# A change to a kernel

A Trainium2 kernel in raw Bass. Each change is traced through the code before it is run; then its result is given, and at the end why.

## The inputs

The reference program's inputs, by name, type and shape:

~~~text
x: float32 [100000, 32]
src: int32 [25000]
dst: int32 [25000]
edge_attr_16: float32 [25000, 16]
edge_weight: float32 [25000]
L0_gnn_kernel: float32 [16, 1024]
L0_gnn_bias: float32 [1024]
L1_gnn_W1: float32 [64, 32]
L1_gnn_b1: float32 [32]
L1_gnn_gamma1: float32 [32]
L1_gnn_beta1: float32 [32]
L1_gnn_W2: float32 [32, 32]
L1_gnn_b2: float32 [32]
L1_gnn_gamma2: float32 [32]
L1_gnn_beta2: float32 [32]
L3_gnn_beta: float32 [1]
L3_gnn_W1: float32 [32, 64]
L3_gnn_b1: float32 [64]
L3_gnn_W2: float32 [64, 32]
L3_gnn_b2: float32 [32]
~~~

## The kernel

This version passes the check below. Parts that the changes do not touch are left out, as marked.

~~~python
import concourse.bass as bass
from concourse import mybir
from contextlib import ExitStack
FP32 = mybir.dt.float32
I32 = mybir.dt.int32
ALU = mybir.AluOpType
ACT = mybir.ActivationFunctionType
AX = mybir.AxisListType
P = 128
D = 32
BOND = 16
H2 = 2 * D
LN_EPS = 1e-05
BN_EPS = 1e-05
MSG_EPS = 1e-07
BIG = 1e38
NOWHERE = 1 << 20
def gnn(nc, x, src, dst, attr, weight, bond_k, bond_b, w1a, b1a, g1a, be1a, w1b, b1b, g1b, be1b,
        beta3, w3a, b3a, w3b, b3b, out):
    NODES = x.shape[0]
    EDGES = src.shape[0]
    TILES = -(-EDGES // (P * 4)) * 4
    SLOTS = P * TILES
    QUADS = TILES // 4
    FULL_P = EDGES // TILES
    REST = EDGES - FULL_P * TILES
    assert FULL_P == P - 1 and 0 < REST < TILES
    SORT_C = 256
    SORT_N = P * SORT_C
    ID_BITS = SORT_N.bit_length() - 1
    HALF = NODES // 2
    LIFT = 1 << (23 - ID_BITS)
    CH = 4
    CT = TILES // CH
    ROW = 20
    LAST_N = -(-NODES // P) * P
    XROWS = 71
    XCH = (NODES // P) // XROWS
    assert XCH * XROWS == NODES // P
    XLEFT = NODES - P * XCH * XROWS
    LOOP = 8
    LOOPS = QUADS // LOOP
    assert LOOPS * LOOP == QUADS - 1
    ctx = ExitStack()
    with ctx:
        def sb(name, shape, dt=FP32):
            return ctx.enter_context(nc.sbuf_tensor(name, shape, dt))
        def pb(name, shape, dt=FP32):
            return ctx.enter_context(nc.psum_tensor(name, shape, dt))
        def sem(name):
            return ctx.enter_context(nc.semaphore(name))
        def dram(name, shape, dt=FP32):
            return nc.dram_tensor(name, shape, dt, kind="Internal").ap()
        sorted_keys = dram("sorted_keys", (SORT_N + 2,))
        edge_rows = dram("edge_rows", (SLOTS, ROW))
        last_slot = dram("last_slot", (LAST_N, 1), I32)
        tables = [dram(f"table{n}", (SLOTS, D)) for n in range(5)]
        x_src = sb("x_src", [P, TILES, D])
        x_dst = sb("x_dst", [P, TILES, D])
        buf_a = sb("buf_a", [P, TILES, D])
        buf_b = sb("buf_b", [P, TILES, D])
        buf_c = sb("buf_c", [P, TILES, D])
        rows = sb("rows", [P, TILES, ROW])
        rows_i = rows[:, :, :].bitcast(I32)
        packed = buf_a[:, :, :].rearrange("p t d -> p (t d)")[:, 0:TILES * ROW].rearrange(
            "p (t r) -> p t r", r=ROW)
        packed_i = packed.bitcast(I32)
        attr_in = buf_b[:, :, 0:BOND]
        key_a = sb("key_a", [P, SORT_C])
        key_b = sb("key_b", [P, SORT_C])
        key_i = sb("key_i", [P, SORT_C], I32)
        key_t = sb("key_t", [P, SORT_C], I32)
# ... lines 73 to 76 left out
        COL_LEVELS = SORT_C.bit_length() - 2
        PART_LEVELS = ID_BITS - COL_LEVELS - 1
        PART_TURNS = P.bit_length() - 1
        sign_col = sb("sign_col", [P, COL_LEVELS, SORT_C])
        sign_part = sb("sign_part", [P, PART_LEVELS])
        zero1 = sb("zero1", [1, 1])
        key_here = sb("key_here", [P, TILES])
        key_prev = sb("key_prev", [P, TILES])
        key_next = sb("key_next", [P, TILES])
        row_index = sb("row_index", [P, TILES], I32)
        src_index = sb("src_index", [P, TILES], I32)
        dst_index = sb("dst_index", [P, TILES], I32)
        tail_index = sb("tail_index", [P, TILES], I32)
        slot_id = sb("slot_id", [P, TILES], I32)
        dst_last = sb("dst_last", [P, TILES], I32)
        weight_s = sb("weight_s", [P, TILES])
        goes_on = sb("goes_on", [P, TILES])
        goes_on_neg = sb("goes_on_neg", [P, TILES])
        not_tail = sb("not_tail", [P, TILES])
# ... lines 96 to 105 left out
        mean = sb("mean", [P, TILES])
        var = sb("var", [P, TILES])
        eps_c = sb("eps_c", [P, 1])
        ident = sb("ident", [P, P])
        ones = sb("ones", [P, P])
# ... lines 111 to 130 left out
        w_t = [sb(f"w_t{n}", [P, 2, P]) for n in range(2)]
        r_t = [sb(f"r_t{n}", [P, 2, P]) for n in range(2)]
        prod = sb("prod", [P, 2, BOND * D])
        x_ring = [sb(f"x_ring{n}", [P, XROWS * D]) for n in range(2)]
        ps_t = [pb(f"ps_t{n}", [P, 4, P]) for n in range(2)]
        ps_u = [pb(f"ps_u{n}", [P, 2, BOND * D]) for n in range(2)]
        ps_o = [pb(f"ps_o{n}", [P, 4, P]) for n in range(2)]
# ... lines 138 to 161 left out
        iotas = sem("iotas")
        ident_made = sem("ident_made")
        keys_blank = sem("keys_blank")
        src_in = sem("src_in")
        edges_blank = sem("edges_blank")
        edges_in = sem("edges_in")
        packed_done = sem("packed_done")
        rows_stored = sem("rows_stored")
        weights_in = sem("weights_in")
        blocks_blank = sem("blocks_blank")
        dve_step = sem("dve_step")
        bond_step = sem("bond_step")
        to_pe = sem("to_pe")
        from_pe = sem("from_pe")
        sorted_done = sem("sorted_done")
        sorted_stored = sem("sorted_stored")
        keys_back = sem("keys_back")
        src_known = sem("src_known")
        last_blank = sem("last_blank")
        last_filled = sem("last_filled")
        x_blank = sem("x_blank")
        got_rows = sem("got_rows")
        dst_known = sem("dst_known")
        got_dst = [sem(f"got_dst{c}") for c in range(CH)]
        got_xs = sem("got_xs")
        last_written = sem("last_written")
        got_last = sem("got_last")
        state_made = sem("state_made")
        state_stored = sem("state_stored")
        centred = sem("centred")
# ... lines 192 to 199 left out
        lin_used = sem("lin_used")
# ... lines 201 to 204 left out
        x_loaded = [sem(f"x_loaded{n}") for n in range(2)]
        x_added = sem("x_added")
        x_stored = [sem(f"x_stored{n}") for n in range(2)]
        out_rows = sem("out_rows")
        final_made = sem("final_made")
        block = ctx.enter_context(nc.Block())
        STEPS = 5
        STATES = 5
        def first_then_second(eng, first, second):
            if eng is None:
                for q in range(QUADS + 1):
                    if q < QUADS:
                        first(q, q % 2)
                    if q and (q % LOOP or q == QUADS):
                        second(q - 1, (q - 1) % 2)
                    elif q:
                        second(q - 1, (q - 1) % 2)
                return
            with eng.Fori(0, LOOPS) as i:
                for j in range(LOOP + 1):
                    if j < LOOP:
                        first(i * LOOP + j, j % 2)
                    if j:
                        second(i * LOOP + j - 1, (j - 1) % 2)
            first(QUADS - 1, (QUADS - 1) % 2)
            second(QUADS - 1, (QUADS - 1) % 2)
        def quad(buf, q):
            return buf[:, bass.ds(q * 4, 4), :].rearrange("p t d -> p (t d)")
        def chunk(buf, c):
            return buf[:, c * CT:(c + 1) * CT]
        def bcast(a, n):
            return a.unsqueeze(len(a.shape)).to_broadcast(list(a.shape) + [n])
        NORMS = [(buf_a, buf_b, var[:, :], D), (buf_a, buf_c, var[:, :], D), (buf_b, buf_c, var[:, :], D),
# ... lines 238 to 240 left out
        def _(sp):
            def by_edge(to, of):
                full = FULL_P * TILES
                yield sp.dma_start(to[0:FULL_P, 0:TILES], of[0:full].rearrange("(p t) k -> p t k", t=TILES))
                yield sp.dma_start(to[FULL_P:P, 0:REST], of[full:EDGES].unsqueeze(0))
            sp.wait_ge(keys_blank, 1)
            for load in by_edge(key_i[:, :].unsqueeze(2), src.unsqueeze(1)):
                load.then_inc(src_in, 16)
            sp.wait_ge(edges_blank, 1)
            for to, of in ((attr_in, attr), (key_prev[:, :].unsqueeze(2), weight.unsqueeze(1)),
                           (dst_index[:, :].unsqueeze(2), dst.unsqueeze(1))):
                for load in by_edge(to, of):
                    load.then_inc(edges_in, 16)
            sp.wait_ge(last_blank, 1)
            sp.dma_start(last_slot[:, 0].rearrange("(p t) -> p t", p=P),
                         buf_c[:, :, :].bitcast(I32).rearrange("p t d -> p (t d)")[:, 0:LAST_N // P])\
                .then_inc(last_filled, 16)
            sp.wait_ge(packed_done, 1)
            sp.dma_start(edge_rows.rearrange("(p t) r -> p t r", p=P), packed).then_inc(rows_stored, 16)
            sp.dma_start(sorted_keys[0:1].unsqueeze(0), zero1[:, :]).then_inc(sorted_stored, 16)
            sp.wait_ge(sorted_done, 1)
            sp.dma_start(sorted_keys[1:1 + SORT_N].rearrange("(p t) -> p t", p=P), key_sorted[:, :])\
                .then_inc(sorted_stored, 16)
            sp.wait_ge(sorted_stored, 32)
            for to, off in ((key_here, 1), (key_prev, 0), (key_next, 2)):
                sp.dma_start(to[:, :], sorted_keys[off:off + SLOTS].rearrange("(p t) -> p t", p=P))\
                    .then_inc(keys_back, 16)
            for n, buf in enumerate((x_src, x_src, buf_c, buf_c, x_src)):
                sp.wait_ge(state_made, n + 1)
                sp.dma_start(tables[n].rearrange("(p t) d -> p t d", p=P), buf[:, :, :])\
                    .then_inc(state_stored, 16)
            sp.wait_ge(state_stored, 16 * STATES)
        @block.scalar
        def _(act):
# ... lines 275 to 277 left out
            def x_rows(t, c):
                return t[0:P * XCH * XROWS, :].rearrange("(p c r) d -> c p (r d)", c=XCH, r=XROWS)[c]
            def load(c):
                if c >= 2:
                    act.wait_ge(x_stored[c % 2], 16 * (c // 2))
                act.dma_start(x_ring[c % 2][:, :], x_rows(x, c)).then_inc(x_loaded[c % 2], 16)
            load(0)
            for c in range(XCH):
                if c + 1 < XCH:
                    load(c + 1)
                act.wait_ge(x_added, c + 1)
                act.dma_start(x_rows(out, c), x_ring[c % 2][:, :]).then_inc(x_stored[c % 2], 16)
            left = x_ring[XCH % 2][0:XLEFT, 0:D]
            act.wait_ge(x_stored[XCH % 2], 16 * (XCH // 2))
            act.dma_start(left, x[P * XCH * XROWS:NODES, :]).then_inc(x_loaded[XCH % 2], 16)
            act.wait_ge(x_added, XCH + 1)
            act.dma_start(out[P * XCH * XROWS:NODES, :], left).then_inc(x_stored[XCH % 2], 16)
            def norm(k):
                of, to, root, count = NORMS[k]
                for c in range(CH):
                    act.wait_ge(centred, k * CH + c + 1)
                    act.activation(chunk(to, c), chunk(of, c), ACT.Square).then_inc(squared, 1)
                act.wait_ge(root_ready, k + 1)
                act.activation(root, root, ACT.Sqrt, bias=eps_c[:, :], scale=1.0 / count).then_inc(rooted, 1)
# ... lines 302 to 313 left out
            def hidden(q, s):
                act.wait_ge(hid_mm, q + 1)
                act.wait_ge(lin_mm, 3 * QUADS + q + 1)
                act.activation(r_t[s][:, :, :], ps_u[s][:, :, 0:P], ACT.Relu, bias=b3a_c[:, :])\
                    .then_inc(hid_done, 1)
            act.sem_inc(copied, 2)
            act.sem_inc(hid_done, 2)
            norm(0)
            first_then_second(act, copy_turned(0, 1), lambda q, s: None)
# ... lines 323 to 334 left out
        def _(gp):
            gp.iota(edge_id[:, 0:TILES], pattern=[[1, TILES]], base=0, channel_multiplier=TILES)\
                .then_inc(iotas, 1)
            gp.iota(edge_id[:, TILES:SORT_C], pattern=[[1, SORT_C - TILES]], base=SLOTS,
                    channel_multiplier=SORT_C - TILES).then_inc(iotas, 1)
            gp.iota(slot_id[:, :], pattern=[[1, TILES]], base=0, channel_multiplier=TILES).then_inc(iotas, 1)
            gp.iota(col_i[:, :], pattern=[[1, SORT_C]], base=0, channel_multiplier=0).then_inc(iotas, 1)
            gp.iota(part_i[:, :], pattern=[[1, 1]], base=0, channel_multiplier=1).then_inc(iotas, 1)
            gp.memset(ident[:, :], 0.0).then_inc(ident_made, 1)
            gp.memset(ones_full[:, :], 1.0).then_inc(ident_made, 1)
            gp.wait_ge(ident_made, 2)
            gp.affine_select(out=ident[:, :], in_=ident[:, :], compare_op=ALU.not_equal, fill=1.0, base=0,
                             pattern=[[-1, P]], channel_multiplier=1).then_inc(ident_made, 1)
            gp.affine_select(out=ones_full[:, :], in_=ones_full[:, :], compare_op=ALU.is_gt, fill=0.0,
                             base=FULL_P, pattern=[[0, P]], channel_multiplier=-1).then_inc(ident_made, 1)
            def gather(to, table, index, t, signal):
                gp.indirect_dma_start(out=to, out_offset=None, in_=table,
                                      in_offset=bass.IndirectOffsetOnAxis(ap=index[:, t:t + 1], axis=0),
                                      bounds_check=min(table.shape[0], NODES) - 1,
                                      oob_is_err=False).then_inc(signal, 16)
            def scatter(table, index, of, t, signal):
                gp.indirect_dma_start(out=table, in_=of, in_offset=None,
                                      out_offset=bass.IndirectOffsetOnAxis(ap=index[:, t:t + 1], axis=0),
                                      bounds_check=NODES - 1, oob_is_err=False).then_inc(signal, 16)
            gp.wait_ge(rows_stored, 16)
            gp.wait_ge(src_known, 1)
            for t in range(TILES):
                gather(rows[:, t, :], edge_rows, row_index, t, got_rows)
            gp.wait_ge(dst_known, 1)
            for t in range(TILES):
                gather(x_dst[:, t, :], x, dst_index, t, got_dst[t // CT])
            gp.wait_ge(x_blank, 1)
            for t in range(TILES):
                gather(x_src[:, t, :], x, src_index, t, got_xs)
            gp.wait_ge(last_filled, 16)
            for t in range(TILES):
                scatter(last_slot, tail_index, slot_id[:, t:t + 1], t, last_written)
            gp.wait_ge(last_written, 16 * TILES)
            for t in range(TILES):
                gather(dst_last[:, t:t + 1], last_slot, dst_index, t, got_last)
            gp.wait_ge(got_last, 16 * TILES)
            for n, buf in enumerate((x_dst, x_dst, buf_b, buf_b, x_dst)):
                gp.wait_ge(state_stored, 16 * (n + 1))
                for t in range(TILES):
                    gather(buf[:, t, :], tables[n], dst_last, t, got_dst[t // CT])
            gp.wait_ge(x_stored[0], 16 * (XCH // 2 + (XCH % 2)  + (1 - XCH % 2)))
            gp.wait_ge(x_stored[1], 16 * (XCH // 2 + XCH % 2))
            gp.wait_ge(final_made, 1)
            for t in range(TILES):
                scatter(out, tail_index, x_src[:, t, :], t, out_rows)
            gp.wait_ge(out_rows, 16 * TILES)
        @block.vector
        def _(v):
            steps = [0]
            def step(ins):
                steps[0] += 1
                ins.then_inc(dve_step, 1)
            def settle():
                v.wait_ge(dve_step, steps[0])
            def link(ins):
                step(ins)
                settle()
            small = [0]
            def pe_does():
                small[0] += 1
                v.sem_inc(to_pe, 1)
                v.wait_ge(from_pe, small[0])
            def over_t(a, n):
                return a.unsqueeze(1).to_broadcast([P, n, D])
            link(v.memset(key_i[:, :], NODES))
            v.sem_inc(keys_blank, 1)
            step(v.memset(attr_in, 0.0))
            step(v.memset(key_prev[:, :], 0.0))
            step(v.memset(dst_index[:, :], 0))
            step(v.memset(packed, 0.0))
            settle()
            v.sem_inc(edges_blank, 1)
            step(v.memset(buf_c[:, :, :].bitcast(I32), NOWHERE))
            step(v.memset(zero1[:, :], 0.0))
            step(v.memset(ones[:, :], 1.0))
            step(v.memset(eps_c[:, :], LN_EPS))
            step(v.memset(x_src[:, :, :], 0.0))
            for t in (bond_bd, w1s_bd, w1d_bd, w2_bd, w3a_bd, w3b_bd):
                step(v.memset(t[:, :], 0.0))
            settle()
            v.sem_inc(last_blank, 1)
            v.sem_inc(x_blank, 1)
            v.sem_inc(blocks_blank, 1)
            v.sem_inc(bond_step, STEPS)
            v.sem_inc(lin_used, 2)
            v.wait_ge(iotas, 5)
            v.wait_ge(src_in, 32)
            link(v.tensor_copy(key_a[:, :], key_i[:, :]))
            link(v.tensor_scalar(key_b[:, :], key_a[:, :], float(HALF), None, ALU.is_ge))
            link(v.tensor_scalar(key_t[:, :], key_a[:, :], float(HALF), None, ALU.is_lt))
            link(v.scalar_tensor_tensor(key_a[:, :], key_b[:, :], -float(HALF), key_a[:, :], ALU.mult, ALU.add))
            link(v.tensor_scalar(key_i[:, :], key_a[:, :], float(LIFT), None, ALU.add))
            link(v.tensor_scalar(key_i[:, :], key_i[:, :], ID_BITS, None, ALU.logical_shift_left))
            link(v.tensor_scalar(key_t[:, :], key_t[:, :], 31, None, ALU.logical_shift_left))
# ... lines 434 to 441 left out
                                     ALU.mult, ALU.add))
            v.wait_ge(edges_in, 16 * 6)
            step(v.tensor_copy(packed[:, :, 0:BOND], attr_in))
            step(v.tensor_copy(packed[:, :, BOND], key_prev[:, :]))
            step(v.tensor_copy(packed_i[:, :, BOND + 1], dst_index[:, :]))
            settle()
            v.sem_inc(packed_done, 1)
            pair = [key_a, key_b]
# ... lines 450 to 462 left out
            def turn_keys():
                pe_does()
                link(v.tensor_copy(pair[1][:, :], ps_key))
                pair.reverse()
# ... lines 467 to 493 left out
            step(v.tensor_scalar(prev, here, half_bit, None, ALU.logical_shift_right))
            step(v.tensor_scalar(nxt, here, (1 << half_bit) - 1, None, ALU.bitwise_and))
            settle()
            link(v.tensor_scalar(src_index[:, :], prev, float(-HALF), float(HALF - LIFT), ALU.mult, ALU.add))
            link(v.tensor_tensor(src_index[:, :], src_index[:, :], nxt, ALU.add))
            v.sem_inc(src_known, 1)
            step(v.scalar_tensor_tensor(tail_index[:, :], not_tail[:, :], float(NOWHERE), src_index[:, :],
                                        ALU.mult, ALU.add))
# ... lines 502 to 513 left out
            link(v.tensor_copy(wide[:, :], from_next[:, 0:1].to_broadcast([P, D])))
            pe_does()
            link(v.tensor_copy(whole_next[:, :], ps_small[0:D, :]))
            v.wait_ge(weights_in, 16 * len(weight_loads))
            link(v.tensor_scalar(rb3a[:, :], b3a_c[0:H2, :], 0.0, None, ALU.max))
            link(v.tensor_copy(rb3a_w[:, :], rb3a[:, :].to_broadcast([H2, P])))
            pe_does()
            link(v.tensor_copy(idle_row[:, :], ps_small[:, 0:D]))
            for c in range(XCH):
                v.wait_ge(x_loaded[c % 2], 16 * (c // 2 + 1))
                ring = x_ring[c % 2][:, :].rearrange("p (r d) -> p r d", d=D)
                link(v.tensor_tensor(ring, ring, over_t(idle_row[:, :], XROWS), ALU.add))
                v.sem_inc(x_added, 1)
            v.wait_ge(x_loaded[XCH % 2], 16 * (XCH // 2 + 1))
            left = x_ring[XCH % 2][0:XLEFT, 0:D]
            link(v.tensor_tensor(left, left, idle_row[0:XLEFT, :], ALU.add))
            v.sem_inc(x_added, 1)
            v.wait_ge(got_rows, 16 * TILES)
            step(v.tensor_copy(dst_index[:, :], rows_i[:, :, BOND + 1]))
            step(v.tensor_copy(weight_s[:, :], rows[:, :, BOND]))
            settle()
            v.sem_inc(dst_known, 1)
            def layer_norm(k, of, passes=None):
                to, sq, _, _ = NORMS[k]
                for c in range(CH):
                    if passes:
                        v.wait_ge(got_dst[c], 16 * CT * passes)
                    part = chunk(mean, c)
                    link(v.tensor_reduce(out=part, in_=chunk(of, c), op=ALU.add, axis=AX.X))
                    link(v.tensor_scalar(part, part, 1.0 / D, None, ALU.mult))
                    link(v.tensor_tensor(chunk(to, c), chunk(of, c), bcast(part, D), ALU.subtract))
                    v.sem_inc(centred, 1)
                for c in range(CH):
                    v.wait_ge(squared, k * CH + c + 1)
                    step(v.tensor_reduce(out=chunk(var, c), in_=chunk(sq, c), op=ALU.add, axis=AX.X))
                settle()
                v.sem_inc(root_ready, 1)
                v.wait_ge(rooted, k + 1)
                link(v.reciprocal(var[:, :], var[:, :]))
                link(v.scalar_tensor_tensor(to[:, :, :], to[:, :, :], 0.0, bcast(var[:, :], D),
                                            ALU.max, ALU.mult))
# ... lines 555 to 595 left out
            def tails_back(to, of):
                link(v.tensor_tensor(to[:, :, :], of[:, :, :], bcast(is_tail[:, :], D), ALU.mult))
                for d in range(D):
                    step(v.tensor_tensor_scan(to[:, ::-1, d], not_tail[:, ::-1], to[:, ::-1, d], 0.0,
                                              op0=ALU.mult, op1=ALU.add))
                step(v.memset(carry_t[:, P:P + 1], 0.0))
                settle()
                pe_does()
                link(v.tensor_tensor_scan(carry_t[:, 0:P][:, ::-1], whole_next[:, ::-1],
                                          ps_small[0:D, ::-1], 0.0, op0=ALU.mult, op1=ALU.add))
                pe_does()
                link(v.tensor_copy(carry[:, :], ps_small[:, 0:D]))
                for d in range(D):
                    step(v.scalar_tensor_tensor(to[:, :, d], from_next[:, :], carry[:, d:d + 1], to[:, :, d],
                                                ALU.mult, ALU.add))
                settle()
            layer_norm(0, x_dst, 1)
            v.wait_ge(last_filled, 16)
            v.sem_inc(input_ready, 1)
            def bond_quad(q, s):
                for h in range(2):
# ... lines 617 to 632 left out
            v.sem_inc(lin_used, QUADS)
            group_prefix(buf_c)
            tails_back(buf_b, buf_c)
            v.wait_ge(got_xs, 16 * TILES)
            link(v.tensor_tensor(x_src[:, :, :], x_src[:, :, :], buf_b[:, :, :], ALU.add))
            v.sem_inc(state_made, 1)
            layer_norm(1, x_src)
# ... lines 640 to 683 left out
            v.wait_ge(state_stored, 16 * STATES)
            def add_quad(q, s):
                v.wait_ge(lin_mm, 3 * QUADS + q + 3)
                v.tensor_tensor(quad(x_src, q), quad(x_src, q), ps_o[s][:, 0, :], ALU.add).then_inc(lin_used, 1)
            first_then_second(v, add_quad, lambda q, s: None)
            v.wait_ge(lin_used, 4 * QUADS + 2)
            v.sem_inc(final_made, 1)
        @block.tensor
        def _(pe):
            small = [0]
            def asked():
                small[0] += 1
                pe.wait_ge(to_pe, small[0])
            def turn_keys(keys):
                asked()
                pe.transpose(ps_t[0][:, 0, :], keys[:, 0:P], ident[:, :])
                pe.transpose(ps_t[0][:, 1, :], keys[:, P:2 * P], ident[:, :]).then_inc(from_pe, 1)
            def turn_wide(a):
                asked()
                pe.transpose(ps_small[0:D, :], a, ident[:, :]).then_inc(from_pe, 1)
            def turn_back(a):
                asked()
                pe.transpose(ps_small[:, 0:D], a, ident[0:D, 0:D]).then_inc(from_pe, 1)
            def group_carry(buf):
                turn_wide(buf[:, TILES - 1, :])
                turn_back(carry_t[:, 0:P])
            def tail_carry(buf):
                turn_wide(buf[:, 0, :])
                turn_back(carry_t[:, 1:P + 1])
# ... lines 713 to 750 left out
            def mlp_products(q, s):
# ... lines 752 to 759 left out
                for u in range(2):
                    last = pe.matmul(ps_o[s][:, 0, H2 * u:H2 * u + H2], r_t[s][:, u, :], w3b_bd[:, :],
                                     start=False, stop=u == 1)
                last.then_inc(lin_mm, 1)
            pe.sem_inc(lin_mm, 2)
            pe.wait_ge(ident_made, 4)
            for n in range(2 * PART_TURNS):
                turn_keys(key_turned[n])
            turn_wide(wide[:, :])
            turn_wide(wide[:, :])
            pe.wait_ge(weights_in, 16 * len(weight_loads))
            asked()
            pe.matmul(ps_small[:, 0:D], rb3a_w[:, :], w3b_bd[0:H2, 0:D], start=True, stop=False)
            pe.matmul(ps_small[:, 0:D], ones[0:1, :], b3b_row[:, 0:D], start=False, stop=True).then_inc(from_pe, 1)
# ... lines 774 to 794 left out
def kernel(**inputs):
# ... lines 796 to 808 left out
    for name in names:
        arrays[f"in_{name}"] = a[name]
        args.append(nc.dram_tensor(f"in_{name}", a[name].shape, mb.dt.from_np(a[name].dtype),
                                   kind="ExternalInput").ap())
    args.append(nc.dram_tensor("out_x", a["x"].shape, mb.dt.float32, kind="ExternalOutput").ap())
    gnn(nc, *args)
    return run(nc, [arrays], core_ids=[0]).results[0]["out_x"]
~~~

## The check

Each version is built for the chip and then run in the instruction-level simulator with its race detector on. The run must end, and the outputs must be finite and agree with the reference within bounds. A version can fail by a data race, a semaphore race, a deadlock, NaN or inf, wrong values, a read of memory that it has not written, or a refusal by the build. The simulator fills memory that was never written with NaN and refuses most reads of bytes that still belong to an earlier tile.

## Change 1, to the kernel above

~~~diff
--- before.py
+++ after.py
@@ -3,6 +3,7 @@
 from contextlib import ExitStack
 FP32 = mybir.dt.float32
 I32 = mybir.dt.int32
+F16 = mybir.dt.float16
 ALU = mybir.AluOpType
 ACT = mybir.ActivationFunctionType
 AX = mybir.AxisListType
@@ -32,12 +33,18 @@
     LIFT = 1 << (23 - ID_BITS)
     CH = 4
     CT = TILES // CH
-    ROW = 20
-    LAST_N = -(-NODES // P) * P
+    W_AT, DST_AT, X_AT = BOND, BOND + 1, BOND + 2
+    ROW = X_AT + D
+    XROW = D + 1
+    LOS = -(-NODES // P)
+    LO_H = LOS // 2
+    LAST_N = LOS * P
     XROWS = 71
     XCH = (NODES // P) // XROWS
     assert XCH * XROWS == NODES // P
     XLEFT = NODES - P * XCH * XROWS
+    HOT = 4
+    HOT_LOOP = 28
     LOOP = 8
     LOOPS = QUADS // LOOP
     assert LOOPS * LOOP == QUADS - 1
@@ -53,19 +60,28 @@
             return nc.dram_tensor(name, shape, dt, kind="Internal").ap()
         sorted_keys = dram("sorted_keys", (SORT_N + 2,))
         edge_rows = dram("edge_rows", (SLOTS, ROW))
-        last_slot = dram("last_slot", (LAST_N, 1), I32)
+        node_last = dram("node_last", (LAST_N,))
+        nodes_x = dram("nodes_x", (NODES, XROW))
         tables = [dram(f"table{n}", (SLOTS, D)) for n in range(5)]
-        x_src = sb("x_src", [P, TILES, D])
-        x_dst = sb("x_dst", [P, TILES, D])
-        buf_a = sb("buf_a", [P, TILES, D])
-        buf_b = sb("buf_b", [P, TILES, D])
+        rows = sb("rows", [P, TILES, ROW])
+        x_src = rows[:, :, X_AT:ROW]
+        x_dst_rows = sb("x_dst_rows", [P, TILES, XROW])
+        x_dst = x_dst_rows[:, :, 0:D]
+        buf_ab = sb("buf_ab", [P, 2, TILES, D])
+        buf_a = buf_ab[:, 0]
+        buf_b = buf_ab[:, 1]
         buf_c = sb("buf_c", [P, TILES, D])
-        rows = sb("rows", [P, TILES, ROW])
-        rows_i = rows[:, :, :].bitcast(I32)
-        packed = buf_a[:, :, :].rearrange("p t d -> p (t d)")[:, 0:TILES * ROW].rearrange(
+        packed = buf_ab[:, :, :, :].rearrange("p a t d -> p (a t d)")[:, 0:TILES * ROW].rearrange(
             "p (t r) -> p t r", r=ROW)
-        packed_i = packed.bitcast(I32)
-        attr_in = buf_b[:, :, 0:BOND]
+        early = buf_c[:, :, :].rearrange("p t d -> p (t d)")
+        PAD = XROWS * XROW
+        x_pad = [early[:, n * PAD:(n + 1) * PAD].rearrange("p (r k) -> p r k", k=XROW) for n in range(2)]
+        early2 = x_dst_rows[:, :, :].rearrange("p t k -> p (t k)")
+        cnt, tot, run, turned_last = (early2[:, n * 896:n * 896 + w] for n, w in
+                                      enumerate((LOS, LOS, LOS, 7 * P)))
+        ones_wide = early2[:, 4 * 896:4 * 896 + LOS]
+        attr_in = rows[:, :, :].rearrange("p t r -> p (t r)")[:, 0:TILES * BOND].rearrange(
+            "p (t k) -> p t k", k=BOND)
         key_a = sb("key_a", [P, SORT_C])
         key_b = sb("key_b", [P, SORT_C])
         key_i = sb("key_i", [P, SORT_C], I32)
@@ -77,7 +93,7 @@
         COL_LEVELS = SORT_C.bit_length() - 2
         PART_LEVELS = ID_BITS - COL_LEVELS - 1
         PART_TURNS = P.bit_length() - 1
-        sign_col = sb("sign_col", [P, COL_LEVELS, SORT_C])
+        sign_col = sb("sign_col", [P, COL_LEVELS, SORT_C], F16)
         sign_part = sb("sign_part", [P, PART_LEVELS])
         zero1 = sb("zero1", [1, 1])
         key_here = sb("key_here", [P, TILES])
@@ -87,8 +103,16 @@
         src_index = sb("src_index", [P, TILES], I32)
         dst_index = sb("dst_index", [P, TILES], I32)
         tail_index = sb("tail_index", [P, TILES], I32)
-        slot_id = sb("slot_id", [P, TILES], I32)
         dst_last = sb("dst_last", [P, TILES], I32)
+        src_raw = dst_last
+        last_sb = sb("last_sb", [P, NODES // P])
+        last_left = sb("last_left", [XLEFT, 1])
+        src_hi = sb("src_hi", [P, TILES])
+        src_lo = sb("src_lo", [P, TILES])
+        lo_iota = sb("lo_iota", [P, LOS], F16)
+        hot_lo = [sb(f"hot_lo{n}", [P, LOS], F16) for n in range(HOT)]
+        hot_hi = [sb(f"hot_hi{n}", [P, P], F16) for n in range(HOT)]
+        upper = sb("upper", [P, P])
         weight_s = sb("weight_s", [P, TILES])
         goes_on = sb("goes_on", [P, TILES])
         goes_on_neg = sb("goes_on_neg", [P, TILES])
@@ -131,7 +155,8 @@
         w_t = [sb(f"w_t{n}", [P, 2, P]) for n in range(2)]
         r_t = [sb(f"r_t{n}", [P, 2, P]) for n in range(2)]
         prod = sb("prod", [P, 2, BOND * D])
-        x_ring = [sb(f"x_ring{n}", [P, XROWS * D]) for n in range(2)]
+        x_ring = [sb("x_ring0", [P, XROWS * D]),
+                  buf_ab[:, :, :, :].rearrange("p a t d -> p (a t d)")[:, TILES * ROW:TILES * ROW + XROWS * D]]
         ps_t = [pb(f"ps_t{n}", [P, 4, P]) for n in range(2)]
         ps_u = [pb(f"ps_u{n}", [P, 2, BOND * D]) for n in range(2)]
         ps_o = [pb(f"ps_o{n}", [P, 4, P]) for n in range(2)]
@@ -177,15 +202,19 @@
         sorted_stored = sem("sorted_stored")
         keys_back = sem("keys_back")
         src_known = sem("src_known")
-        last_blank = sem("last_blank")
-        last_filled = sem("last_filled")
-        x_blank = sem("x_blank")
+        hot_made = sem("hot_made")
+        hot_used = sem("hot_used")
+        counted = sem("counted")
+        last_made = sem("last_made")
+        last_stored = sem("last_stored")
+        last_back = sem("last_back")
+        x_padded = sem("x_padded")
+        padded_stored = [sem(f"padded_stored{n}") for n in range(2)]
         got_rows = sem("got_rows")
         dst_known = sem("dst_known")
+        last_known = sem("last_known")
         got_dst = [sem(f"got_dst{c}") for c in range(CH)]
         got_xs = sem("got_xs")
-        last_written = sem("last_written")
-        got_last = sem("got_last")
         state_made = sem("state_made")
         state_stored = sem("state_stored")
         centred = sem("centred")
@@ -215,9 +244,7 @@
                 for q in range(QUADS + 1):
                     if q < QUADS:
                         first(q, q % 2)
-                    if q and (q % LOOP or q == QUADS):
-                        second(q - 1, (q - 1) % 2)
-                    elif q:
+                    if q:
                         second(q - 1, (q - 1) % 2)
                 return
             with eng.Fori(0, LOOPS) as i:
@@ -244,19 +271,14 @@
                 yield sp.dma_start(to[0:FULL_P, 0:TILES], of[0:full].rearrange("(p t) k -> p t k", t=TILES))
                 yield sp.dma_start(to[FULL_P:P, 0:REST], of[full:EDGES].unsqueeze(0))
             sp.wait_ge(keys_blank, 1)
-            for load in by_edge(key_i[:, :].unsqueeze(2), src.unsqueeze(1)):
-                load.then_inc(src_in, 16)
+            for to in (src_raw, key_i):
+                for load in by_edge(to[:, :].unsqueeze(2), src.unsqueeze(1)):
+                    load.then_inc(src_in, 16)
             sp.wait_ge(edges_blank, 1)
             for to, of in ((attr_in, attr), (key_prev[:, :].unsqueeze(2), weight.unsqueeze(1)),
                            (dst_index[:, :].unsqueeze(2), dst.unsqueeze(1))):
                 for load in by_edge(to, of):
                     load.then_inc(edges_in, 16)
-            sp.wait_ge(last_blank, 1)
-            sp.dma_start(last_slot[:, 0].rearrange("(p t) -> p t", p=P),
-                         buf_c[:, :, :].bitcast(I32).rearrange("p t d -> p (t d)")[:, 0:LAST_N // P])\
-                .then_inc(last_filled, 16)
-            sp.wait_ge(packed_done, 1)
-            sp.dma_start(edge_rows.rearrange("(p t) r -> p t r", p=P), packed).then_inc(rows_stored, 16)
             sp.dma_start(sorted_keys[0:1].unsqueeze(0), zero1[:, :]).then_inc(sorted_stored, 16)
             sp.wait_ge(sorted_done, 1)
             sp.dma_start(sorted_keys[1:1 + SORT_N].rearrange("(p t) -> p t", p=P), key_sorted[:, :])\
@@ -265,6 +287,21 @@
             for to, off in ((key_here, 1), (key_prev, 0), (key_next, 2)):
                 sp.dma_start(to[:, :], sorted_keys[off:off + SLOTS].rearrange("(p t) -> p t", p=P))\
                     .then_inc(keys_back, 16)
+            sp.wait_ge(last_made, 1)
+            by_lo = node_last.rearrange("(l h) -> l h", h=P)
+            whole_blocks = LOS // P
+            tl = turned_last.rearrange("p (b h) -> p b h", h=P)
+            sp.dma_start(by_lo[0:whole_blocks * P].rearrange("(b l) h -> l b h", l=P), tl[:, 0:whole_blocks])\
+                .then_inc(last_stored, 16)
+            sp.dma_start(by_lo[whole_blocks * P:LOS], tl[0:LOS - whole_blocks * P, whole_blocks])\
+                .then_inc(last_stored, 16)
+            sp.wait_ge(last_stored, 32)
+            full = P * XCH * XROWS
+            sp.dma_start(last_sb[:, :], node_last[0:full].rearrange("(p r) -> p r", p=P)).then_inc(last_back, 16)
+            sp.dma_start(last_left[:, :], node_last[full:NODES].unsqueeze(1)).then_inc(last_back, 16)
+            sp.wait_ge(packed_done, 1)
+            sp.wait_ge(got_xs, 16 * TILES)
+            sp.dma_start(edge_rows.rearrange("(p t) r -> p t r", p=P), packed).then_inc(rows_stored, 16)
             for n, buf in enumerate((x_src, x_src, buf_c, buf_c, x_src)):
                 sp.wait_ge(state_made, n + 1)
                 sp.dma_start(tables[n].rearrange("(p t) d -> p t d", p=P), buf[:, :, :])\
@@ -281,17 +318,32 @@
                 if c >= 2:
                     act.wait_ge(x_stored[c % 2], 16 * (c // 2))
                 act.dma_start(x_ring[c % 2][:, :], x_rows(x, c)).then_inc(x_loaded[c % 2], 16)
+            def pad(c, ring, tail, padded, to):
+                act.wait_ge(x_loaded[c % 2], 16 * (c // 2 + 1))
+                if c >= 2:
+                    act.wait_ge(padded_stored[c % 2], 16 * (c // 2))
+                act.activation(padded[:, :, D], tail, ACT.Copy).then_inc(x_padded, 1)
+                act.activation(padded[:, :, 0:D], ring, ACT.Copy).then_inc(x_padded, 1)
+                act.wait_ge(x_padded, 2 * c + 2)
+                act.dma_start(to, padded).then_inc(padded_stored[c % 2], 16)
+            full = P * XCH * XROWS
+            padded_rows = nodes_x[0:full].rearrange("(p c r) k -> c p r k", c=XCH, r=XROWS)
+            left = x_ring[XCH % 2][0:XLEFT, 0:D]
             load(0)
+            act.wait_ge(last_back, 32)
             for c in range(XCH):
                 if c + 1 < XCH:
                     load(c + 1)
+                pad(c, x_ring[c % 2][:, :].rearrange("p (r d) -> p r d", d=D),
+                    last_sb[:, c * XROWS:(c + 1) * XROWS], x_pad[c % 2], padded_rows[c])
                 act.wait_ge(x_added, c + 1)
                 act.dma_start(x_rows(out, c), x_ring[c % 2][:, :]).then_inc(x_stored[c % 2], 16)
-            left = x_ring[XCH % 2][0:XLEFT, 0:D]
             act.wait_ge(x_stored[XCH % 2], 16 * (XCH // 2))
-            act.dma_start(left, x[P * XCH * XROWS:NODES, :]).then_inc(x_loaded[XCH % 2], 16)
+            act.dma_start(left, x[full:NODES, :]).then_inc(x_loaded[XCH % 2], 16)
+            pad(XCH, left.unsqueeze(1), last_left[:, :], x_pad[XCH % 2][0:XLEFT, 0:1],
+                nodes_x[full:NODES].unsqueeze(1))
             act.wait_ge(x_added, XCH + 1)
-            act.dma_start(out[P * XCH * XROWS:NODES, :], left).then_inc(x_stored[XCH % 2], 16)
+            act.dma_start(out[full:NODES, :], left).then_inc(x_stored[XCH % 2], 16)
             def norm(k):
                 of, to, root, count = NORMS[k]
                 for c in range(CH):
@@ -316,6 +368,8 @@
                 act.wait_ge(lin_mm, 3 * QUADS + q + 1)
                 act.activation(r_t[s][:, :, :], ps_u[s][:, :, 0:P], ACT.Relu, bias=b3a_c[:, :])\
                     .then_inc(hid_done, 1)
+            for n in range(2):
+                act.wait_ge(x_stored[n], 16 * ((XCH + 2 - n) // 2))
             act.sem_inc(copied, 2)
             act.sem_inc(hid_done, 2)
             norm(0)
@@ -337,12 +391,16 @@
                 .then_inc(iotas, 1)
             gp.iota(edge_id[:, TILES:SORT_C], pattern=[[1, SORT_C - TILES]], base=SLOTS,
                     channel_multiplier=SORT_C - TILES).then_inc(iotas, 1)
-            gp.iota(slot_id[:, :], pattern=[[1, TILES]], base=0, channel_multiplier=TILES).then_inc(iotas, 1)
+            gp.iota(lo_iota[:, :], pattern=[[1, LOS]], base=0, channel_multiplier=0,
+                    allow_small_or_imprecise_dtypes=True).then_inc(iotas, 1)
             gp.iota(col_i[:, :], pattern=[[1, SORT_C]], base=0, channel_multiplier=0).then_inc(iotas, 1)
             gp.iota(part_i[:, :], pattern=[[1, 1]], base=0, channel_multiplier=1).then_inc(iotas, 1)
             gp.memset(ident[:, :], 0.0).then_inc(ident_made, 1)
             gp.memset(ones_full[:, :], 1.0).then_inc(ident_made, 1)
-            gp.wait_ge(ident_made, 2)
+            gp.memset(upper[:, :], 1.0).then_inc(ident_made, 1)
+            gp.wait_ge(ident_made, 3)
+            gp.affine_select(out=upper[:, :], in_=upper[:, :], compare_op=ALU.is_ge, fill=0.0, base=0,
+                             pattern=[[1, P]], channel_multiplier=-1).then_inc(ident_made, 1)
             gp.affine_select(out=ident[:, :], in_=ident[:, :], compare_op=ALU.not_equal, fill=1.0, base=0,
                              pattern=[[-1, P]], channel_multiplier=1).then_inc(ident_made, 1)
             gp.affine_select(out=ones_full[:, :], in_=ones_full[:, :], compare_op=ALU.is_gt, fill=0.0,
@@ -350,38 +408,35 @@
             def gather(to, table, index, t, signal):
                 gp.indirect_dma_start(out=to, out_offset=None, in_=table,
                                       in_offset=bass.IndirectOffsetOnAxis(ap=index[:, t:t + 1], axis=0),
-                                      bounds_check=min(table.shape[0], NODES) - 1,
+                                      bounds_check=table.shape[0] - 1,
                                       oob_is_err=False).then_inc(signal, 16)
             def scatter(table, index, of, t, signal):
                 gp.indirect_dma_start(out=table, in_=of, in_offset=None,
                                       out_offset=bass.IndirectOffsetOnAxis(ap=index[:, t:t + 1], axis=0),
                                       bounds_check=NODES - 1, oob_is_err=False).then_inc(signal, 16)
+            gp.wait_ge(edges_blank, 1)
+            gp.wait_ge(src_in, 16 * 4)
+            for t in range(TILES):
+                gather(packed[:, t, X_AT:ROW], x, src_raw, t, got_xs)
             gp.wait_ge(rows_stored, 16)
             gp.wait_ge(src_known, 1)
             for t in range(TILES):
                 gather(rows[:, t, :], edge_rows, row_index, t, got_rows)
             gp.wait_ge(dst_known, 1)
+            for n in range(2):
+                gp.wait_ge(padded_stored[n], 16 * ((XCH + 2 - n) // 2))
             for t in range(TILES):
-                gather(x_dst[:, t, :], x, dst_index, t, got_dst[t // CT])
-            gp.wait_ge(x_blank, 1)
-            for t in range(TILES):
-                gather(x_src[:, t, :], x, src_index, t, got_xs)
-            gp.wait_ge(last_filled, 16)
-            for t in range(TILES):
-                scatter(last_slot, tail_index, slot_id[:, t:t + 1], t, last_written)
-            gp.wait_ge(last_written, 16 * TILES)
-            for t in range(TILES):
-                gather(dst_last[:, t:t + 1], last_slot, dst_index, t, got_last)
-            gp.wait_ge(got_last, 16 * TILES)
+                gather(x_dst_rows[:, t, :], nodes_x, dst_index, t, got_dst[t // CT])
+            gp.wait_ge(last_known, 1)
             for n, buf in enumerate((x_dst, x_dst, buf_b, buf_b, x_dst)):
                 gp.wait_ge(state_stored, 16 * (n + 1))
                 for t in range(TILES):
                     gather(buf[:, t, :], tables[n], dst_last, t, got_dst[t // CT])
-            gp.wait_ge(x_stored[0], 16 * (XCH // 2 + (XCH % 2)  + (1 - XCH % 2)))
-            gp.wait_ge(x_stored[1], 16 * (XCH // 2 + XCH % 2))
+            for n in range(2):
+                gp.wait_ge(x_stored[n], 16 * ((XCH + 2 - n) // 2))
             gp.wait_ge(final_made, 1)
             for t in range(TILES):
-                scatter(out, tail_index, x_src[:, t, :], t, out_rows)
+                scatter(out, tail_index, buf_c[:, t, :], t, out_rows)
             gp.wait_ge(out_rows, 16 * TILES)
         @block.vector
         def _(v):
@@ -401,7 +456,9 @@
                 v.wait_ge(from_pe, small[0])
             def over_t(a, n):
                 return a.unsqueeze(1).to_broadcast([P, n, D])
-            link(v.memset(key_i[:, :], NODES))
+            step(v.memset(key_i[:, :], NODES))
+            step(v.memset(src_raw[:, :], NODES))
+            settle()
             v.sem_inc(keys_blank, 1)
             step(v.memset(attr_in, 0.0))
             step(v.memset(key_prev[:, :], 0.0))
@@ -409,25 +466,28 @@
             step(v.memset(packed, 0.0))
             settle()
             v.sem_inc(edges_blank, 1)
-            step(v.memset(buf_c[:, :, :].bitcast(I32), NOWHERE))
             step(v.memset(zero1[:, :], 0.0))
             step(v.memset(ones[:, :], 1.0))
             step(v.memset(eps_c[:, :], LN_EPS))
-            step(v.memset(x_src[:, :, :], 0.0))
+            step(v.memset(ones_wide, 1.0))
             for t in (bond_bd, w1s_bd, w1d_bd, w2_bd, w3a_bd, w3b_bd):
                 step(v.memset(t[:, :], 0.0))
             settle()
-            v.sem_inc(last_blank, 1)
-            v.sem_inc(x_blank, 1)
             v.sem_inc(blocks_blank, 1)
             v.sem_inc(bond_step, STEPS)
             v.sem_inc(lin_used, 2)
             v.wait_ge(iotas, 5)
-            v.wait_ge(src_in, 32)
+            v.wait_ge(src_in, 16 * 4)
             link(v.tensor_copy(key_a[:, :], key_i[:, :]))
-            link(v.tensor_scalar(key_b[:, :], key_a[:, :], float(HALF), None, ALU.is_ge))
-            link(v.tensor_scalar(key_t[:, :], key_a[:, :], float(HALF), None, ALU.is_lt))
-            link(v.scalar_tensor_tensor(key_a[:, :], key_b[:, :], -float(HALF), key_a[:, :], ALU.mult, ALU.add))
+            step(v.tensor_scalar(key_b[:, :], key_a[:, :], -1.0, float(HALF - 1), ALU.mult, ALU.add))
+            step(v.tensor_scalar(key_t[:, :], key_a[:, :], float(HALF), None, ALU.is_lt))
+            step(v.tensor_scalar(tail_index[:, :], key_i[:, 0:TILES], P - 1, None, ALU.bitwise_and))
+            step(v.tensor_scalar(row_index[:, :], key_i[:, 0:TILES], P.bit_length() - 1, None,
+                                 ALU.logical_shift_right))
+            settle()
+            step(v.tensor_copy(src_hi[:, :], tail_index[:, :]))
+            step(v.tensor_copy(src_lo[:, :], row_index[:, :]))
+            link(v.scalar_tensor_tensor(key_a[:, :], key_a[:, :], -float(HALF), key_b[:, :], ALU.add, ALU.max))
             link(v.tensor_scalar(key_i[:, :], key_a[:, :], float(LIFT), None, ALU.add))
             link(v.tensor_scalar(key_i[:, :], key_i[:, :], ID_BITS, None, ALU.logical_shift_left))
             link(v.tensor_scalar(key_t[:, :], key_t[:, :], 31, None, ALU.logical_shift_left))
@@ -442,8 +502,8 @@
                                      ALU.mult, ALU.add))
             v.wait_ge(edges_in, 16 * 6)
             step(v.tensor_copy(packed[:, :, 0:BOND], attr_in))
-            step(v.tensor_copy(packed[:, :, BOND], key_prev[:, :]))
-            step(v.tensor_copy(packed_i[:, :, BOND + 1], dst_index[:, :]))
+            step(v.tensor_copy(packed[:, :, W_AT], key_prev[:, :]))
+            step(v.tensor_copy(packed[:, :, DST_AT], dst_index[:, :]))
             settle()
             v.sem_inc(packed_done, 1)
             pair = [key_a, key_b]
@@ -494,8 +554,10 @@
             step(v.tensor_scalar(prev, here, half_bit, None, ALU.logical_shift_right))
             step(v.tensor_scalar(nxt, here, (1 << half_bit) - 1, None, ALU.bitwise_and))
             settle()
-            link(v.tensor_scalar(src_index[:, :], prev, float(-HALF), float(HALF - LIFT), ALU.mult, ALU.add))
-            link(v.tensor_tensor(src_index[:, :], src_index[:, :], nxt, ALU.add))
+            link(v.tensor_scalar(mean[:, :], prev, -2.0, 1.0, ALU.mult, ALU.add))
+            link(v.scalar_tensor_tensor(mean[:, :], nxt, -float(LIFT), mean[:, :], ALU.add, ALU.mult))
+            link(v.scalar_tensor_tensor(mean[:, :], prev, -1.0, mean[:, :], ALU.mult, ALU.add))
+            link(v.tensor_scalar(src_index[:, :], mean[:, :], float(HALF), None, ALU.add))
             v.sem_inc(src_known, 1)
             step(v.scalar_tensor_tensor(tail_index[:, :], not_tail[:, :], float(NOWHERE), src_index[:, :],
                                         ALU.mult, ALU.add))
@@ -514,23 +576,56 @@
             link(v.tensor_copy(wide[:, :], from_next[:, 0:1].to_broadcast([P, D])))
             pe_does()
             link(v.tensor_copy(whole_next[:, :], ps_small[0:D, :]))
+            def hot(t, s):
+                v.wait_ge(hot_used, t + 1)
+                v.tensor_scalar(hot_lo[s][:, :], lo_iota[:, :], src_lo[:, bass.ds(t, 1)], None, ALU.is_equal)\
+                    .then_inc(hot_made, 1)
+                v.tensor_scalar(hot_hi[s][:, :], lo_iota[:, 0:P], src_hi[:, bass.ds(t, 1)], None, ALU.is_equal)\
+                    .then_inc(hot_made, 1)
+            with v.Fori(0, TILES // HOT_LOOP) as i:
+                for j in range(HOT_LOOP):
+                    hot(i * HOT_LOOP + j, j % HOT)
+            v.wait_ge(counted, 1)
+            for h in range(2):
+                step(v.tensor_copy(cnt[:, h * LO_H:(h + 1) * LO_H], ps_o[h][:, :, :].rearrange(
+                    "p a b -> p (a b)")[:, 0:LO_H]))
+            settle()
+            pe_does()
+            for h in range(2):
+                part = slice(h * LO_H, (h + 1) * LO_H)
+                step(v.tensor_copy(tot[:, part], ps_u[1][:, h, 0:LO_H]))
+            settle()
+            link(v.tensor_tensor_scan(run, ones_wide, tot, -1.0, op0=ALU.mult, op1=ALU.add))
+            link(v.tensor_tensor(run, run, tot, ALU.subtract))
+            for h in range(2):
+                part = slice(h * LO_H, (h + 1) * LO_H)
+                step(v.tensor_tensor(run[:, part], run[:, part], ps_u[0][:, h, 0:LO_H], ALU.add))
+            step(v.tensor_scalar(cnt, cnt, 0.0, float(NOWHERE), ALU.is_equal, ALU.mult))
+            settle()
+            link(v.tensor_tensor(run, run, cnt, ALU.add))
+            pe_does()
+            for b in range(-(-LOS // P)):
+                w = min(P, LOS - b * P)
+                step(v.tensor_copy(turned_last[0:w, b * P:(b + 1) * P], ps_t[b // 4][0:w, b % 4, :]))
+            settle()
+            v.sem_inc(last_made, 1)
             v.wait_ge(weights_in, 16 * len(weight_loads))
             link(v.tensor_scalar(rb3a[:, :], b3a_c[0:H2, :], 0.0, None, ALU.max))
             link(v.tensor_copy(rb3a_w[:, :], rb3a[:, :].to_broadcast([H2, P])))
             pe_does()
             link(v.tensor_copy(idle_row[:, :], ps_small[:, 0:D]))
             for c in range(XCH):
-                v.wait_ge(x_loaded[c % 2], 16 * (c // 2 + 1))
+                v.wait_ge(x_padded, 2 * c + 2)
                 ring = x_ring[c % 2][:, :].rearrange("p (r d) -> p r d", d=D)
                 link(v.tensor_tensor(ring, ring, over_t(idle_row[:, :], XROWS), ALU.add))
                 v.sem_inc(x_added, 1)
-            v.wait_ge(x_loaded[XCH % 2], 16 * (XCH // 2 + 1))
+            v.wait_ge(x_padded, 2 * XCH + 2)
             left = x_ring[XCH % 2][0:XLEFT, 0:D]
             link(v.tensor_tensor(left, left, idle_row[0:XLEFT, :], ALU.add))
             v.sem_inc(x_added, 1)
             v.wait_ge(got_rows, 16 * TILES)
-            step(v.tensor_copy(dst_index[:, :], rows_i[:, :, BOND + 1]))
-            step(v.tensor_copy(weight_s[:, :], rows[:, :, BOND]))
+            step(v.tensor_copy(dst_index[:, :], rows[:, :, DST_AT]))
+            step(v.tensor_copy(weight_s[:, :], rows[:, :, W_AT]))
             settle()
             v.sem_inc(dst_known, 1)
             def layer_norm(k, of, passes=None):
@@ -610,7 +705,8 @@
                                                 ALU.mult, ALU.add))
                 settle()
             layer_norm(0, x_dst, 1)
-            v.wait_ge(last_filled, 16)
+            link(v.tensor_copy(dst_last[:, :], x_dst_rows[:, :, D]))
+            v.sem_inc(last_known, 1)
             v.sem_inc(input_ready, 1)
             def bond_quad(q, s):
                 for h in range(2):
@@ -633,7 +729,6 @@
             v.sem_inc(lin_used, QUADS)
             group_prefix(buf_c)
             tails_back(buf_b, buf_c)
-            v.wait_ge(got_xs, 16 * TILES)
             link(v.tensor_tensor(x_src[:, :, :], x_src[:, :, :], buf_b[:, :, :], ALU.add))
             v.sem_inc(state_made, 1)
             layer_norm(1, x_src)
@@ -684,7 +779,9 @@
             v.wait_ge(state_stored, 16 * STATES)
             def add_quad(q, s):
                 v.wait_ge(lin_mm, 3 * QUADS + q + 3)
-                v.tensor_tensor(quad(x_src, q), quad(x_src, q), ps_o[s][:, 0, :], ALU.add).then_inc(lin_used, 1)
+                v.tensor_tensor(buf_c[:, bass.ds(q * 4, 4), :], x_src[:, bass.ds(q * 4, 4), :],
+                                ps_o[s][:, 0, :].rearrange("p (t d) -> p t d", d=D), ALU.add)\
+                    .then_inc(lin_used, 1)
             first_then_second(v, add_quad, lambda q, s: None)
             v.wait_ge(lin_used, 4 * QUADS + 2)
             v.sem_inc(final_made, 1)
@@ -762,11 +859,38 @@
                                      start=False, stop=u == 1)
                 last.then_inc(lin_mm, 1)
             pe.sem_inc(lin_mm, 2)
-            pe.wait_ge(ident_made, 4)
+            pe.sem_inc(hot_used, HOT)
+            pe.wait_ge(ident_made, 6)
             for n in range(2 * PART_TURNS):
                 turn_keys(key_turned[n])
             turn_wide(wide[:, :])
             turn_wide(wide[:, :])
+            def count(t, s, start=False, stop=False):
+                pe.wait_ge(hot_made, 2 * t + 2)
+                for h in range(2):
+                    last = pe.matmul(ps_o[h][:, :, :].rearrange("p a b -> p (a b)")[:, 0:LO_H], hot_hi[s][:, :],
+                                     hot_lo[s][:, h * LO_H:(h + 1) * LO_H], start=start, stop=stop)
+                last.then_inc(hot_used, 1)
+            for j in range(HOT_LOOP):
+                count(j, j % HOT, start=j == 0)
+            with pe.Fori(1, TILES // HOT_LOOP - 1) as i:
+                for j in range(HOT_LOOP):
+                    count(i * HOT_LOOP + j, j % HOT)
+            for j in range(HOT_LOOP):
+                count(TILES - HOT_LOOP + j, j % HOT, stop=j == HOT_LOOP - 1)
+            pe.wait_ge(hot_used, TILES + HOT)
+            pe.sem_inc(counted, 1)
+            asked()
+            for h in range(2):
+                part = cnt[:, h * LO_H:(h + 1) * LO_H]
+                pe.matmul(ps_u[0][:, h, 0:LO_H], upper[:, :], part, start=True, stop=True)
+                last = pe.matmul(ps_u[1][:, h, 0:LO_H], ones[:, :], part, start=True, stop=True)
+            last.then_inc(from_pe, 1)
+            asked()
+            for b in range(-(-LOS // P)):
+                w = min(P, LOS - b * P)
+                last = pe.transpose(ps_t[b // 4][0:w, b % 4, :], run[:, b * P:b * P + w], ident[:, :])
+            last.then_inc(from_pe, 1)
             pe.wait_ge(weights_in, 16 * len(weight_loads))
             asked()
             pe.matmul(ps_small[:, 0:D], rb3a_w[:, :], w3b_bd[0:H2, 0:D], start=True, stop=False)
~~~

### Trace

1. Hunks in order.
   - Constants: F16, ROW 50, XROW 33, LOS, LO_H, HOT 4, HOT_LOOP 28.
   - DRAM: `last_slot` is replaced by `node_last` and `nodes_x`.
   - SBUF: `x_src` moves into `rows`, `x_dst` into `x_dst_rows`, and `buf_a`/`buf_b` into `buf_ab`. `x_pad` lies on `buf_c`, and `cnt`, `tot`, `run`, `turned_last` and `ones_wide` lie on `x_dst_rows`. `attr_in` lies on `rows`, `src_raw` on `dst_last`, `x_ring[1]` on `buf_ab`. `sign_col` becomes F16, and the hot tiles and `upper` are new.
   - Semaphores: `hot_made`, `hot_used`, `counted`, `last_made`, `last_stored`, `last_back`, `x_padded`, `padded_stored`, `last_known`.
   - SP: second src load, node_last store and reload, later edge_rows store.
   - ACT: `pad`. GpSimd: `upper`, early x gather, 33-wide gather, final scatter from `buf_c`.
   - DVE: key fold, counting, prefix, inverse fold, `dst_last` copy, `add_quad`. PE: `count`, prefix products, transposes.

2. Sizes. QUADS is 8k+1 and TILES must divide by 28, which fits QUADS 49, TILES 196, SLOTS 25088, SORT_N 32768. XCH 11 gives NODES//P = 781 and LOS 782 if a remainder exists, as with NODES 100000: LO_H 391, XLEFT 32. These values satisfy all asserts and are used below.

3. Does everything aliased fit? `packed` takes 196*50 = 9800 of 12544 words, and `x_ring[1]` takes 9800 to 12072. `x_pad` needs 2*2343 = 4686 of 6272. `ones_wide` ends at 3584+782 = 4366 of 6468. The changed SBUF per partition was 125440+15680+18176+7168 = 166464 bytes. It becomes 39200+25872+50176+25088+9088+3584 = 153008, plus 14052 for new tiles, minus 784, so 166276 bytes. No growth.

4. Key order. For n < HALF, `key_b` = HALF-1-n is the maximum and carries the sign bit. For n >= HALF, n-HALF wins. Negative floats of larger magnitude sort first, so n rises across the sort. The largest magnitude is (50000+256)<<15, below the inf pattern 65280<<15. The inverse gives -(HALF-1-n)-1+HALF = n below and n above. Pads have key NODES and land last.

5. Counting loop. `hot_used` starts at 4. For t=0 DVE waits 1; for t=4 it waits 5, which needs count(0); for t=195 it waits 196, which needs count(191), the last user of slot 3. PE waits `hot_made` 2t+2. PE covers 0..27, 28..167 (i = 1..5) and 168..195. It then waits 200 = 4+196 and raises `counted`. Slots agree because 28 % 4 is 0. F16 holds 0..781 exactly.

6. PSUM. `ps_o[0]` and `ps_o[1]` are one bank each, and N is 391. Only j=0 has start=True, once per bank, so no partial sum loses its bits; the Trainium skill's PSUM page states that such a clear covers a bank. Could DVE still be reading `ps_small` in one of these banks? The copy to `whole_next` is linked before the first `hot`, and PE waits on `hot_made`. The bank is quiet either way. `ps_u` halves are one bank each, and `from_pe` sits on the last matmul. The TensorE page gives program-order completion for matmuls, which covers the earlier ones.

7. Prefix mathematics. `upper[k,m]` is 1 for m >= k, giving an inclusive sum over hi. The scan from -1 minus `tot` gives the exclusive lo sum minus 1. Their sum is the last slot of node lo*128+hi. Empty nodes receive 1<<20. Pads count at hi 32, lo 781, which is node 100000, outside all real nodes. All values are exact in fp32.

8. Store and reload. Six whole blocks go to rows 0..767 of `by_lo`, and 14 rows remain from block 6. `last_stored` 32 counts both before the reloads. Partition p of `last_sb` holds nodes p*781+r, the same order as `(p c r)` in `x_rows`. `last_left` has 32 rows.

9. Padding ring. c=0: `x_loaded[0]` 16, then two activations, `x_padded` 2, then store. c=2: waits `padded_stored[0]` 16. c=11: slot 1 waits 80, and chunks 1, 3, 5, 7, 9 give 5*16. DVE changes the ring only at `x_padded` 2c+2, after ACT read it. Totals are 6 per slot, and (13-n)//2 is 6 for n=0 and n=1.

10. Does `x_ring[1]` collide with `buf_b`? The first printed writer of that region is ACT's Square in norm(0), behind both `x_stored` waits. `layer_norm(0)` writes `buf_a`, words 0..6271, which overlap only `packed`; its store finished before `rows_stored`, which `got_rows` follows.

11. Does the gather into `x_dst_rows` clobber `turned_last`? GpSimd waits on both `padded_stored` values, which need `last_back`, which follows `last_stored`. `x_pad` on `buf_c` is finished by the same waits, before layer_norm(0) ends.

12. Early gather. It waits `edges_blank` (packed zeroed) and `src_in` 64 (four loads). Pad index 100000 exceeds x's bound and leaves zeros. DVE meanwhile writes columns 0..17 and the gather 18..49: disjoint bytes. SP waits both `packed_done` and `got_xs`. `attr_in` is consumed before `packed_done`, hence before `rows` is gathered. `src_raw` is overwritten as `dst_last` only after layer_norm(0), behind `got_rows`.

13. Deadlock. SP reaches `last_made` after issuing `keys_back` loads; DVE's counting needs only PE and DVE. ACT needs `last_back`. `rows_stored` follows on SP, then `got_rows`, `dst_known`, `got_dst`. `ident_made` reaches 3+3 = 6 and `iotas` 5. The chain has no cycle.

14. Final add. `add_quad` writes `buf_c` after `state_stored` 80, so the table stores reading `buf_c` are complete. The write of quad q waits for quad q's product. The strided `x_src` no longer goes through `quad`, whose merge of (t d) would not be one step; any other such use would lie in lines left out. The left-out sort code reading F16 signs likewise cannot be judged; signs of one are exact.

15. `dst_last` is copied after all four `got_dst` waits, and `last_known` follows a linked copy. Values near 1048576+25087 exceed SLOTS-1 and are skipped, as empty nodes need.

16. Forecast: no fault follows from the printed lines. The riskiest new access is `x_ring[1]` inside `buf_b`; it is closed by `act.wait_ge(x_stored[n], 16 * ((XCH + 2 - n) // 2))` before norm(0). Residual risk lies in left-out uses of `quad` and `sign_col`.

Verdict before the run: it passes the check (chance of passing: 83 in 100).

### Result

The version failed with a data race.

~~~text
RaceCondition: Single-core race (core 0)
READ(zero1) without proper synchronization with prior op WRITE(zero1) which is DVE instruction #7, but this READ is only synchronized with DVE instructions through #6. The current op is SDMA packets on HWDGE queue of SP (qSPDynamicHW) engines 0 (#10 on engine 0).
Prior Instruction I-6120 : DVE Memset out=[dt.float32@zero1_set:[[1, 1], [1, 1]]] mode=Const constant=0  update:S[dve_step]++1
Current Instruction I-64 :  SP DMACopy out=[dt.float32@sorted_keys_set:[[1, 1], [1, 1]]] in=[dt.float32@zero1_set:[[1, 1], [1, 1]]] queue=qSPDynamicHW mode=Copy oob_is_err=True cce_op=AluOpType.bypass single_packet=False ant_dge_precooked=True  update:S[sorted_stored]+=16
~~~

## Trying a fix

The message says that SP's copy of `zero1` into `sorted_keys[0:1]` reads what DVE instruction #7 writes, while SP is synchronised with DVE only through #6. DVE's first memsets are `key_i`, `src_raw`, `attr_in`, `key_prev`, `dst_index` and `packed`, numbers 1 to 6; `settle()` and `edges_blank` follow, and the memset of `zero1` is number 7. Before the change SP waited for `last_blank`, raised after that memset had settled, and for `packed_done`. The change deletes the first wait and moves the second below the copy, so `edges_blank` is the last wait before it. The repair must put the memset under a wait that SP already makes: issuing it before that `settle()` does so without delaying the copy behind the sort. The `key_prev` reload also lost its `packed_done` wait, but `sorted_done` likely follows those reads.

~~~diff
--- before.py
+++ after.py
@@ -465,7 +465,7 @@
             step(v.memset(dst_index[:, :], 0))
             step(v.memset(packed, 0.0))
+            step(v.memset(zero1[:, :], 0.0))
             settle()
             v.sem_inc(edges_blank, 1)
-            step(v.memset(zero1[:, :], 0.0))
             step(v.memset(ones[:, :], 1.0))
             step(v.memset(eps_c[:, :], LN_EPS))
~~~

`settle()` now waits for seven memsets before `edges_blank` rises, so SP's existing wait covers `zero1`. The number of `step` calls is unchanged, since one line only moves, and no space is added. No new wait can close a cycle. The remaining risk is a second fault that this early race hid, in the overlaid buffers, the counting loop or left-out users of `x_src` and `sign_col`; the printed waits around those overlays appear sufficient. Chance of passing: 80 in 100.

The patched version passed the check.

The run confirms that the memset of `zero1` now lies under a wait SP already makes; the patched version was not run on a chip. The patch cures the fault and keeps the change. The edge loads and the early `x` gather, which also wait for `edges_blank`, now stand behind one more memset. A new `sp.wait_ge(blocks_blank, 1)` before the copy would also cover the memset, so the repair did not have to use a wait that SP already makes. Calling the `key_prev` reload covered by `sorted_done` rests on left-out lines.

## Why change 1 failed

The Trainium skill's overview gives the rule: engines synchronise only through semaphores, and unsynchronised access to the same memory is a real hazard. A signal therefore covers only what had settled before it was raised. Without a signal that covers the memset, a chip could copy the stale word into `sorted_keys[0]`.

The trace in hindsight. No step visited the `zero1` DMA. Step 1 records SP as "second src load, node_last store and reload, later edge_rows store". It omits that the removed and moved lines took `sp.wait_ge(last_blank, 1)` and `sp.wait_ge(packed_done, 1)` from in front of that DMA.

Step 13 follows SP only for deadlock, asking whether each wait is met and never what each unmoved DMA still waits for. Step 12 uses `packed_done` for the edge_rows store and for the life of `attr_in`, never for the `zero1` DMA that it used to precede. Step 16 is therefore false where it says that no fault follows from the printed lines: this race does.

Recounting the space total in step 3, the `hot_used` values in step 5 and the ring counts in step 9 gives the same numbers.

To carry over. When a change removes or moves a wait on a queue, take each unchanged instruction that followed it and find what still orders it after the earlier writes of the bytes it reads and the earlier accesses of the bytes it writes. A semaphore with an unrelated name, here `last_blank`, may have been one that ordered it.
